# DLRM tower: order of the first-tile table split between ScalarE and VectorE, place of the hot group, and place of the second MLP layer

A Trainium2 kernel in raw Bass, reviewed for correctness before it was run.

## The reference

~~~python
import numpy as np
import jax
import jax.numpy as jnp
def _softmax(x, axis=-1):
    return jax.nn.softmax(x, axis=axis)
def _gelu(x):
    return jax.nn.gelu(x, approximate=True)
def _silu(x):
    return jax.nn.silu(x)
def _sigmoid(x):
    return jax.nn.sigmoid(x)
def _layernorm(x, axis=-1, eps=1e-05):
    m = jnp.mean(x, axis=axis, keepdims=True)
    v = jnp.var(x, axis=axis, keepdims=True)
    return (x - m) / jnp.sqrt(v + eps)
def _scatter_add(tgt, idx, src, axis=0):
    return tgt.at[idx].add(src)
def _segment_sum(src, seg, n):
    return jax.ops.segment_sum(src, seg, n)
kernel_name = 'mk_dlrm_tower_d1_rec_r8_537a46'
def setup_inputs(seed: int=0):
    np.random.seed(seed)
    _w = jnp.asarray
    def _rec_inputs():
        import jax
        import jax.numpy as jnp
        _tk = jax.random.key(seed)
        dense_ctx = jax.random.normal(jax.random.fold_in(_tk, 190), (2048, 16), jnp.float32)
        ids = jnp.stack([jax.random.randint(jax.random.fold_in(_tk, 200 + f), (2048,), 0, v, jnp.int32) for f, v in enumerate([1250, 1250, 1250, 12500, 12500, 1250, 1000, 1000, 12500, 12500, 1000, 12500, 12500, 1250, 12500, 12500, 1250, 1250, 1000, 1000, 1250, 1250, 1000, 1000, 1250, 1000, 1250, 1000, 1000, 1000, 1000, 1250])], axis=1)
        tbl_0 = 0.05 * jax.random.normal(jax.random.fold_in(_tk, 500 + 0), (1250, 256), jnp.float32)
        tbl_1 = 0.05 * jax.random.normal(jax.random.fold_in(_tk, 500 + 1), (1250, 256), jnp.float32)
        tbl_2 = 0.05 * jax.random.normal(jax.random.fold_in(_tk, 500 + 2), (1250, 256), jnp.float32)
        tbl_3 = 0.05 * jax.random.normal(jax.random.fold_in(_tk, 500 + 3), (12500, 256), jnp.float32)
        tbl_4 = 0.05 * jax.random.normal(jax.random.fold_in(_tk, 500 + 4), (12500, 256), jnp.float32)
        tbl_5 = 0.05 * jax.random.normal(jax.random.fold_in(_tk, 500 + 5), (1250, 256), jnp.float32)
        tbl_6 = 0.05 * jax.random.normal(jax.random.fold_in(_tk, 500 + 6), (1000, 256), jnp.float32)
        tbl_7 = 0.05 * jax.random.normal(jax.random.fold_in(_tk, 500 + 7), (1000, 256), jnp.float32)
        tbl_8 = 0.05 * jax.random.normal(jax.random.fold_in(_tk, 500 + 8), (12500, 256), jnp.float32)
        tbl_9 = 0.05 * jax.random.normal(jax.random.fold_in(_tk, 500 + 9), (12500, 256), jnp.float32)
        tbl_10 = 0.05 * jax.random.normal(jax.random.fold_in(_tk, 500 + 10), (1000, 256), jnp.float32)
        tbl_11 = 0.05 * jax.random.normal(jax.random.fold_in(_tk, 500 + 11), (12500, 256), jnp.float32)
        tbl_12 = 0.05 * jax.random.normal(jax.random.fold_in(_tk, 500 + 12), (12500, 256), jnp.float32)
        tbl_13 = 0.05 * jax.random.normal(jax.random.fold_in(_tk, 500 + 13), (1250, 256), jnp.float32)
        tbl_14 = 0.05 * jax.random.normal(jax.random.fold_in(_tk, 500 + 14), (12500, 256), jnp.float32)
        tbl_15 = 0.05 * jax.random.normal(jax.random.fold_in(_tk, 500 + 15), (12500, 256), jnp.float32)
        tbl_16 = 0.05 * jax.random.normal(jax.random.fold_in(_tk, 500 + 16), (1250, 256), jnp.float32)
        tbl_17 = 0.05 * jax.random.normal(jax.random.fold_in(_tk, 500 + 17), (1250, 256), jnp.float32)
        tbl_18 = 0.05 * jax.random.normal(jax.random.fold_in(_tk, 500 + 18), (1000, 256), jnp.float32)
        tbl_19 = 0.05 * jax.random.normal(jax.random.fold_in(_tk, 500 + 19), (1000, 256), jnp.float32)
        tbl_20 = 0.05 * jax.random.normal(jax.random.fold_in(_tk, 500 + 20), (1250, 256), jnp.float32)
        tbl_21 = 0.05 * jax.random.normal(jax.random.fold_in(_tk, 500 + 21), (1250, 256), jnp.float32)
        tbl_22 = 0.05 * jax.random.normal(jax.random.fold_in(_tk, 500 + 22), (1000, 256), jnp.float32)
        tbl_23 = 0.05 * jax.random.normal(jax.random.fold_in(_tk, 500 + 23), (1000, 256), jnp.float32)
        tbl_24 = 0.05 * jax.random.normal(jax.random.fold_in(_tk, 500 + 24), (1250, 256), jnp.float32)
        tbl_25 = 0.05 * jax.random.normal(jax.random.fold_in(_tk, 500 + 25), (1000, 256), jnp.float32)
        tbl_26 = 0.05 * jax.random.normal(jax.random.fold_in(_tk, 500 + 26), (1250, 256), jnp.float32)
        tbl_27 = 0.05 * jax.random.normal(jax.random.fold_in(_tk, 500 + 27), (1000, 256), jnp.float32)
        tbl_28 = 0.05 * jax.random.normal(jax.random.fold_in(_tk, 500 + 28), (1000, 256), jnp.float32)
        tbl_29 = 0.05 * jax.random.normal(jax.random.fold_in(_tk, 500 + 29), (1000, 256), jnp.float32)
        tbl_30 = 0.05 * jax.random.normal(jax.random.fold_in(_tk, 500 + 30), (1000, 256), jnp.float32)
        tbl_31 = 0.05 * jax.random.normal(jax.random.fold_in(_tk, 500 + 31), (1250, 256), jnp.float32)
        _rk = jax.random.fold_in(_tk, 7)
        W_top1 = 0.0441942 * jax.random.normal(jax.random.fold_in(_tk, 801), (512, 512), jnp.float32)
        W_top2 = 0.0441942 * jax.random.normal(jax.random.fold_in(_tk, 802), (512, 256), jnp.float32)
        W_top3 = 0.0625 * jax.random.normal(jax.random.fold_in(_tk, 803), (256, 1), jnp.float32)
        b_top1 = jnp.zeros((512,), jnp.float32)
        b_top2 = jnp.zeros((256,), jnp.float32)
        return (dense_ctx, ids, tbl_0, tbl_1, tbl_2, tbl_3, tbl_4, tbl_5, tbl_6, tbl_7, tbl_8, tbl_9, tbl_10, tbl_11, tbl_12, tbl_13, tbl_14, tbl_15, tbl_16, tbl_17, tbl_18, tbl_19, tbl_20, tbl_21, tbl_22, tbl_23, tbl_24, tbl_25, tbl_26, tbl_27, tbl_28, tbl_29, tbl_30, tbl_31, W_top1, b_top1, W_top2, b_top2, W_top3)
    dense_ctx, ids, tbl_0, tbl_1, tbl_2, tbl_3, tbl_4, tbl_5, tbl_6, tbl_7, tbl_8, tbl_9, tbl_10, tbl_11, tbl_12, tbl_13, tbl_14, tbl_15, tbl_16, tbl_17, tbl_18, tbl_19, tbl_20, tbl_21, tbl_22, tbl_23, tbl_24, tbl_25, tbl_26, tbl_27, tbl_28, tbl_29, tbl_30, tbl_31, W_top1, b_top1, W_top2, b_top2, W_top3 = _rec_inputs()
    def _L0_rec_setup():
        import jax, jax.numpy as jnp
        import numpy as np
        B, N, D = (1024, 32, 256)
        key = jax.random.key(seed)
        x = jax.random.normal(key, (B, N, D), dtype=jnp.float32)
        return {'x': x}
    _L0_rec_all = _L0_rec_setup()
    _L0_rec_in = {k: v for k, v in _L0_rec_all.items() if k in ()}
    del _L0_rec_all
    return {'dense_ctx': dense_ctx, 'ids': ids, 'tbl_0': tbl_0, 'tbl_1': tbl_1, 'tbl_2': tbl_2, 'tbl_3': tbl_3, 'tbl_4': tbl_4, 'tbl_5': tbl_5, 'tbl_6': tbl_6, 'tbl_7': tbl_7, 'tbl_8': tbl_8, 'tbl_9': tbl_9, 'tbl_10': tbl_10, 'tbl_11': tbl_11, 'tbl_12': tbl_12, 'tbl_13': tbl_13, 'tbl_14': tbl_14, 'tbl_15': tbl_15, 'tbl_16': tbl_16, 'tbl_17': tbl_17, 'tbl_18': tbl_18, 'tbl_19': tbl_19, 'tbl_20': tbl_20, 'tbl_21': tbl_21, 'tbl_22': tbl_22, 'tbl_23': tbl_23, 'tbl_24': tbl_24, 'tbl_25': tbl_25, 'tbl_26': tbl_26, 'tbl_27': tbl_27, 'tbl_28': tbl_28, 'tbl_29': tbl_29, 'tbl_30': tbl_30, 'tbl_31': tbl_31, 'W_top1': W_top1, 'b_top1': b_top1, 'W_top2': W_top2, 'b_top2': b_top2, 'W_top3': W_top3}
def reference(dense_ctx, ids, tbl_0, tbl_1, tbl_2, tbl_3, tbl_4, tbl_5, tbl_6, tbl_7, tbl_8, tbl_9, tbl_10, tbl_11, tbl_12, tbl_13, tbl_14, tbl_15, tbl_16, tbl_17, tbl_18, tbl_19, tbl_20, tbl_21, tbl_22, tbl_23, tbl_24, tbl_25, tbl_26, tbl_27, tbl_28, tbl_29, tbl_30, tbl_31, W_top1, b_top1, W_top2, b_top2, W_top3):
    import jax
    import jax.numpy as jnp
    def _L0_rec_ref(x):
        import jax, jax.numpy as jnp
        import numpy as np
        B, N, D = (1024, 32, 256)
        b, n, d = x.shape
        iu, ju = jnp.triu_indices(n, k=1)
        dots = jnp.einsum('bnd,bmd->bnm', x, x)
        return dots[:, iu, ju]
    e = jnp.stack([tbl_0[ids[:, 0]], tbl_1[ids[:, 1]], tbl_2[ids[:, 2]], tbl_3[ids[:, 3]], tbl_4[ids[:, 4]], tbl_5[ids[:, 5]], tbl_6[ids[:, 6]], tbl_7[ids[:, 7]], tbl_8[ids[:, 8]], tbl_9[ids[:, 9]], tbl_10[ids[:, 10]], tbl_11[ids[:, 11]], tbl_12[ids[:, 12]], tbl_13[ids[:, 13]], tbl_14[ids[:, 14]], tbl_15[ids[:, 15]], tbl_16[ids[:, 16]], tbl_17[ids[:, 17]], tbl_18[ids[:, 18]], tbl_19[ids[:, 19]], tbl_20[ids[:, 20]], tbl_21[ids[:, 21]], tbl_22[ids[:, 22]], tbl_23[ids[:, 23]], tbl_24[ids[:, 24]], tbl_25[ids[:, 25]], tbl_26[ids[:, 26]], tbl_27[ids[:, 27]], tbl_28[ids[:, 28]], tbl_29[ids[:, 29]], tbl_30[ids[:, 30]], tbl_31[ids[:, 31]]], axis=1)
    z = _L0_rec_ref(e)
    z = z.reshape(z.shape[0], -1)
    h = jnp.concatenate([z, dense_ctx], axis=1)
    h = jnp.maximum(h @ W_top1 + b_top1, 0.0)
    h = jnp.maximum(h @ W_top2 + b_top2, 0.0)
    y = h @ W_top3
    return y
_drawn_inputs = setup_inputs
def setup_inputs(seed=0):
    import zlib
    import numpy as np
    out = dict(_drawn_inputs(seed))
    spreads = {'b_top1': (0.0, 0.1), 'b_top2': (0.0, 0.1)}
    factors = {}
    for name, (base, spread) in spreads.items():
        noise = np.random.default_rng([zlib.crc32(name.encode()), seed]).standard_normal(out[name].shape)
        drawn = base * np.exp(spread * noise) if base else spread * noise
        out[name] = jnp.asarray(drawn.astype(out[name].dtype))
    for name, factor in factors.items():
        out[name] = (out[name] * factor).astype(out[name].dtype)
    return out
~~~

## The kernel before

This version passed the check below.

~~~python
from contextlib import ExitStack
import concourse.bass as bass
from concourse import mybir
F32 = mybir.dt.float32
BF16 = mybir.dt.bfloat16
I32 = mybir.dt.int32
ALU = mybir.AluOpType
ACT = mybir.ActivationFunctionType
P = 128
SQ = 32
FG = 4
HOTS = (2, 1)
HOT = max(HOTS)
PARTS = 3
RING = 3
def slot_order(table_rows):
    by_size = sorted(range(len(table_rows)), key=lambda f: (table_rows[f], -f))
    hot = sorted(by_size[:HOT])
    return hot + [f for f in range(len(table_rows)) if f not in hot]
def pick_order(fields, n_dense):
    n = len(fields)
    half = n // 2
    def row(slot_a, slot_b):
        a, b = sorted((fields[slot_a], fields[slot_b]))
        return a * (n - 1) - a * (a - 1) // 2 + b - a - 1
    order = []
    for j in range(n - 1):
        for k in range(1, half + 1):
            order.append(row(j, j + k) if j + k < n else row(j + k - n, j + 1))
    return order + [n * (n - 1) // 2 + d for d in range(n_dense)]
def dlrm_tower(nc, dense, ids, tables, fields, w1, b1, w2, b2, w3, out):
    B, N = ids.shape
    D = tables[0].shape[1]
    ND = dense.shape[1]
    F1, H1 = w1.shape
    H2 = w2.shape[1]
    TILES = B // P
    STEPS = TILES // 2
    DC = D // P
    NG = N // FG
    Q = P // SQ
    HALF = N // 2
    FC = F1 // P
    C1 = H1 // P
    C2 = H2 // P
    BLOCKS = 4
    BG = SQ // BLOCKS
    USES = NG + BLOCKS
    V = tables[fields[0]].shape[0]
    VC = -(-V // P)
    VP = V // VC
    assert USES % RING == 0 and HOT < FG and VP * VC == V
    assert all(tables[f].shape[0] == V for f in fields[:HOT])
    assert N == SQ and DC == 2 and ND == HALF and F1 == N * HALF and TILES % 2 == 0
    with ExitStack() as ctx:
        def sb(name, shape, dt=F32):
            return ctx.enter_context(nc.sbuf_tensor(name, shape, dt))
        def psum(name, shape):
            return ctx.enter_context(nc.psum_tensor(name, shape, F32))
        def sem(name):
            return ctx.enter_context(nc.semaphore(name))
        ids_all = sb("ids_all", [P, TILES, N], I32)
        ids_now = sb("ids_now", [P, 2, N], I32)
        rows = [sb(f"rows{u}", [P, N - HOTS[u], D]) for u in range(2)]
        turned = sb("turned", [P, DC, SQ, Q, N])
        blocks = sb("blocks", [P, SQ, N])
        squares = sb("squares", [P, N * N])
        picked = sb("picked", [P, 2, F1])
        feats = sb("feats", [P, FC, P])
        hid1 = sb("hid1", [P, C1, P])
        hid2 = sb("hid2", [P, C2, P])
        y_row = sb("y_row", [1, B])
        w1_sb = sb("w1_sb", [P, FC, H1])
        w2_sb = sb("w2_sb", [P, C1, H2])
        w3_sb = sb("w3_sb", [P, C2])
        b1_sb = sb("b1_sb", [P, C1])
        b2_sb = sb("b2_sb", [P, C2])
        ident = sb("ident", [P, P])
        hot_rest = sb("hot_rest", [VP, HOT, VC, D])
        hot_part = sb("hot_part", [VP, PARTS, HOT, VC, D], BF16)
        hot_ids = sb("hot_ids", [P, HOT])
        one_hot = sb("one_hot", [VP, 2, VC, HOT, P], BF16)
        row_int = sb("row_int", [VP, VC], I32)
        row_no = sb("row_no", [VP, VC])
        ring_ps = [psum(f"ring_ps{k}", [P, 2, FG, P]) for k in range(RING)]
        feat_ps = psum("feat_ps", [P, FC, P])
        hid1_ps = feat_ps
        hid2_ps = psum("hid2_ps", [P, FC, P])
        y_ps = hid2_ps[0:1, C2, :]
        ids_ps = hid2_ps[0:VP, 0:HOT, :]
        ids_first = sem("ids_first")
        ids_landed = sem("ids_landed")
        ids_copied = sem("ids_copied")
        weights_landed = sem("weights_landed")
        ident_zero = sem("ident_zero")
        ident_ready = sem("ident_ready")
        rows_landed = [[sem(f"rows_landed{u}_{g}") for g in range(NG)] for u in range(2)]
        ring_ready = sem("ring_ready")
        ring_moved = [sem("ring_moved_dve"), sem("ring_moved_act")]
        tables_landed = [sem(f"tables_landed{h}") for h in range(HOT)]
        row_ints_made = sem("row_ints_made")
        row_nos_made = sem("row_nos_made")
        parts_made_act = sem("parts_made_act")
        parts_made_dve = sem("parts_made_dve")
        hot_ids_made = sem("hot_ids_made")
        ids_turned = sem("ids_turned")
        one_hot_made = sem("one_hot_made")
        squared = sem("squared")
        pairs_picked = sem("pairs_picked")
        dense_landed = [sem(f"dense_landed{u}") for u in range(2)]
        feat_ready = sem("feat_ready")
        feat_moved = sem("feat_moved")
        hid1_ready = sem("hid1_ready")
        hid1_moved = sem("hid1_moved")
        hid2_ready = sem("hid2_ready")
        hid2_moved = sem("hid2_moved")
        y_ready = sem("y_ready")
        y_moved = sem("y_moved")
        y_stored = sem("y_stored")
        flat = squares[:]
        pairs = bass.AP(flat.tensor, flat.offset + 1, [list(flat.ap[0]), [N + 1, N - 1], [1, HALF]])
        block = ctx.enter_context(nc.Block())
        def groups(first, u):
            return [1, 2, 3, 4, 0, *range(5, NG)] if first and u == 0 else list(range(NG))
        def cold_slots(g, u):
            return range(max(g * FG, HOTS[u]), (g + 1) * FG)
        def steps(eng, body):
            body(0, True, False)
            with eng.Fori(1, STEPS - 1) as i:
                body(i, False, False)
            body(STEPS - 1, False, True)
        N_WEIGHTS = 5
        @block.sync
        def _(sp):
            ids_t = ids.rearrange("(t p) f -> p t f", p=P)
            sp.dma_start(ids_now[:], ids_t[:, 0:2, :]).then_inc(ids_first, 16)
            sp.dma_start(ids_all[:], ids_t).then_inc(ids_landed, 16)
            sp.wait_ge(rows_landed[0][1], 16 * FG)
            for h in range(HOT):
                sp.dma_start(hot_rest[:, h, :, :], tables[fields[h]].rearrange("(p c) d -> p c d", c=VC)).then_inc(tables_landed[h], 16)
            sp.wait_ge(rows_landed[0][3], 16 * FG)
            sp.dma_start(w1_sb[:], w1.rearrange("(c p) n -> p c n", p=P)).then_inc(weights_landed, 16)
            sp.dma_start(w2_sb[:], w2.rearrange("(c p) n -> p c n", p=P)).then_inc(weights_landed, 16)
            with nc.allow_non_contiguous_dma(reason="a bias column for each partition, a few hundred elements"):
                sp.dma_start(b1_sb[:], b1.rearrange("(c p) -> p c", p=P)).then_inc(weights_landed, 16)
                sp.dma_start(b2_sb[:], b2.rearrange("(c p) -> p c", p=P)).then_inc(weights_landed, 16)
                sp.dma_start(w3_sb[:], w3.rearrange("(c p) a -> p (c a)", p=P)).then_inc(weights_landed, 16)
            def body(i, first, last):
                for u in range(2):
                    if not first:
                        sp.wait_ge(feat_ready, i * 2 + (u - 1))
                    sp.dma_start(picked[:, u, F1 - ND:], dense[bass.ds(i * (2 * P) + u * P, P), :]).then_inc(dense_landed[u], 16)
            steps(sp, body)
            sp.wait_ge(y_moved, TILES)
            sp.dma_start(out.rearrange("b a -> a b"), y_row[:]).then_inc(y_stored, 16)
            sp.wait_ge(y_stored, 16)
        @block.gpsimd
        def _(pool):
            pool.memset(ident[:], 0.0).then_inc(ident_zero, 1)
            pool.wait_ge(ident_zero, 1)
            pool.affine_select(out=ident[:], in_=ident[:], compare_op=ALU.not_equal, fill=1.0, base=0,
                               pattern=[[-1, P]], channel_multiplier=1).then_inc(ident_ready, 1)
            pool.iota(row_int[:], [[1, VC]], base=0, channel_multiplier=VC).then_inc(row_ints_made, 1)
            pool.wait_ge(ids_first, 16)
            def body(i, first, last):
                if not first:
                    ids_count = [pool.snap(i * 2 + (u - 1)) for u in range(2)]
                    turn_count = [pool.snap(i * (4 * USES) + (u - 2) * (2 * USES) + 2 * NG) for u in range(2)]
                    for count in ids_count + turn_count:
                        pool.compute_val(count)
                for u in range(2):
                    if not first:
                        pool.wait_ge(ids_first, 16)
                        pool.wait_ge(ids_copied, ids_count[u])
                        pool.wait_ge(ring_ready, turn_count[u])
                    for g in groups(first, u):
                        for f in cold_slots(g, u):
                            pool.indirect_dma_start(
                                rows[u][:, f - HOTS[u], :], None, tables[fields[f]],
                                bass.IndirectOffsetOnAxis(ap=ids_now[:, u, fields[f]:fields[f] + 1], axis=0),
                            ).then_inc(rows_landed[u][g], 16)
            steps(pool, body)
        @block.tensor
        def _(pe):
            def ring_free(i, u, first, use):
                if not (first and u == 0 and use < RING):
                    for moved in ring_moved:
                        pe.wait_ge(moved, i * (2 * USES) + (u * USES + use + 1 - RING))
            def look_up(u, bank, c):
                for h in range(HOTS[u]):
                    for v in range(VC):
                        for part in range(PARTS):
                            pe.matmul(bank[:, h, :], hot_part[:, part, h, v, c * P:(c + 1) * P],
                                      one_hot[:, u, v, h, :], start=(v == 0 and part == 0),
                                      stop=(v == VC - 1 and part == PARTS - 1))
            def turn(i, u, first, use, g):
                ring_free(i, u, first, use)
                bank = [ring_ps[use % RING][:, c, :, :] for c in range(DC)]
                cold = cold_slots(g, u)
                if g == 0:
                    if first and u == 0:
                        pe.wait_ge(parts_made_act, 2 * HOT)
                        pe.wait_ge(parts_made_dve, 2 * HOT)
                    pe.wait_ge(one_hot_made, i * 2 + (u + 1))
                    for c in range(DC):
                        look_up(u, bank[c], c)
                pe.wait_ge(rows_landed[u][g], i * (16 * len(cold)) + 16 * len(cold))
                for c in range(DC):
                    for f in cold:
                        last = pe.transpose(bank[c][:, f - g * FG, :], rows[u][:, f - HOTS[u], c * P:(c + 1) * P], ident[:])
                    last.then_inc(ring_ready, 1)
            def dot(i, u, first, b):
                if b == 0:
                    for moved in ring_moved:
                        pe.wait_ge(moved, i * (2 * USES) + (u * USES + NG))
                ring_free(i, u, first, NG + b)
                for g in range(BG):
                    product = ring_ps[(NG + b) % RING][:, g // FG, g % FG, :]
                    for c in range(DC):
                        x = turned[:, c, b * BG + g, :, :].rearrange("p q f -> p (q f)")
                        last = pe.matmul(product, x, x, start=(c == 0), stop=(c == DC - 1))
                    if g % FG == FG - 1:
                        last.then_inc(ring_ready, 1)
            def turn_ids(n, slot, first_tile):
                pe.wait_ge(hot_ids_made, n + 1)
                if not isinstance(n, int) or n > 0:
                    if first_tile:
                        pe.wait_ge(one_hot_made, 1)
                    else:
                        pe.wait_ge(y_moved, n - 1)
                for h in range(HOTS[slot]):
                    last = pe.transpose(ids_ps[:, h, :], hot_ids[:, h:h + 1].to_broadcast([P, VP]), ident[:])
                last.then_inc(ids_turned, 1)
            def feature(n, v, landed, first_tile):
                pe.wait_ge(pairs_picked, n + 1)
                pe.wait_ge(dense_landed[v], landed)
                if not first_tile:
                    pe.wait_ge(hid1_moved, n * C1)
                for c in range(FC):
                    last = pe.transpose(feat_ps[:, c, :], picked[:, v, c * P:(c + 1) * P], ident[:])
                last.then_inc(feat_ready, 1)
            def layer1(n, first_tile):
                if first_tile:
                    pe.wait_ge(weights_landed, 16 * N_WEIGHTS)
                pe.wait_ge(feat_moved, n + 1)
                for m in range(C1):
                    for c in range(FC):
                        last = pe.matmul(hid1_ps[:, m, :], w1_sb[:, c, m * P:(m + 1) * P], feats[:, c, :],
                                         start=(c == 0), stop=(c == FC - 1))
                last.then_inc(hid1_ready, 1)
            def layer2(n, last=False):
                pe.wait_ge(hid1_moved, n * C1 + C1)
                if last:
                    pe.wait_ge(y_moved, n)
                else:
                    pe.wait_ge(one_hot_made, n + 2)
                for m in range(C2):
                    for c in range(C1):
                        last = pe.matmul(hid2_ps[:, m, :], w2_sb[:, c, m * P:(m + 1) * P], hid1[:, c, :],
                                         start=(c == 0), stop=(c == C1 - 1))
                last.then_inc(hid2_ready, 1)
            def layer3(n):
                pe.wait_ge(hid2_moved, n * C2 + C2)
                for c in range(C2):
                    last = pe.matmul(y_ps, w3_sb[:, c:c + 1], hid2[:, c, :], start=(c == 0), stop=(c == C2 - 1))
                last.then_inc(y_ready, 1)
            pe.wait_ge(ident_ready, 1)
            turn_ids(0, 0, True)
            def body(i, first, last):
                for u in range(2):
                    before = i * 2 + (u - 1)
                    mlp = not (first and u == 0)
                    first_mlp = first and u == 1
                    for use, g in enumerate(groups(first, u)):
                        turn(i, u, first, use, g)
                        if mlp and use == 0:
                            feature(before, 1 - u, i * 16 + u * 16, first_mlp)
                        if mlp and use == 2:
                            layer1(before, first_mlp)
                    if mlp:
                        layer2(before)
                    dot(i, u, first, 0)
                    if mlp:
                        layer3(before)
                    dot(i, u, first, 1)
                    if not (last and u == 1):
                        turn_ids(before + 2, 1 - u, first and u == 0)
                    dot(i, u, first, 2)
                    dot(i, u, first, 3)
            steps(pe, body)
            feature(TILES - 1, 1, STEPS * 16, False)
            layer1(TILES - 1, False)
            layer2(TILES - 1, last=True)
            layer3(TILES - 1)
        def move_turned(eng, copy, c, i, u, use, g):
            eng.wait_ge(ring_ready, i * (4 * USES) + (u * 2 * USES + 2 * use + 1 + c))
            copy(turned[:, c, :, :, g * FG:(g + 1) * FG],
                 ring_ps[use % RING][:, c, :, :].rearrange("p f (q g) -> p g q f", q=Q)).then_inc(ring_moved[c], 1)
        def move_dots(eng, copy, moved, quarters, i, u, b):
            eng.wait_ge(ring_ready, i * (4 * USES) + (u * 2 * USES + 2 * (NG + b) + 2))
            for q in quarters:
                part = slice(q * SQ, (q + 1) * SQ)
                last = copy(blocks[part, b * BG:(b + 1) * BG, :],
                            ring_ps[(NG + b) % RING][part, :, :, q * N:(q + 1) * N].rearrange("p a g f -> p (a g) f"))
            last.then_inc(moved, 1)
        @block.vector
        def _(dve):
            def move_y(n):
                dve.wait_ge(y_ready, n + 1)
                dve.tensor_copy(y_row[:, bass.ds(n * P, P)], y_ps).then_inc(y_moved, 1)
            def find_ids(n, slot, copied):
                if copied:
                    dve.wait_ge(ids_copied, n - 1)
                if not isinstance(n, int) or n > 0:
                    dve.wait_ge(ids_turned, n)
                for h in range(HOTS[slot]):
                    f = fields[h]
                    last = dve.tensor_copy(hot_ids[:, h:h + 1], ids_now[:, slot, f:f + 1])
                last.then_inc(hot_ids_made, 1)
            def make_one_hot(n, slot):
                dve.wait_ge(ids_turned, n + 1)
                for v in range(VC):
                    last = dve.tensor_scalar(one_hot[:, slot, v, 0:HOTS[slot], :], ids_ps[:, 0:HOTS[slot], :], row_no[:, v:v + 1], None, ALU.is_equal)
                last.then_inc(one_hot_made, 1)
            def split(h):
                dve.wait_ge(parts_made_act, 2 * h + 1)
                dve.tensor_tensor(hot_rest[:, h], hot_rest[:, h], hot_part[:, 0, h], ALU.subtract).then_inc(parts_made_dve, 1)
                dve.wait_ge(parts_made_act, 2 * h + 2)
                dve.tensor_tensor(hot_part[:, 2, h], hot_rest[:, h], hot_part[:, 1, h], ALU.subtract).then_inc(parts_made_dve, 1)
            dve.wait_ge(row_ints_made, 1)
            dve.tensor_copy(row_no[:], row_int[:]).then_inc(row_nos_made, 1)
            dve.wait_ge(ids_first, 16)
            find_ids(0, 0, False)
            dve.wait_ge(row_nos_made, 1)
            make_one_hot(0, 0)
            def body(i, first, last):
                for u in range(2):
                    n = i * 2 + u
                    if not (last and u == 1):
                        find_ids(n + 1, 1 - u, not (first and u == 0))
                    for use, g in enumerate(groups(first, u)):
                        move_turned(dve, dve.tensor_copy, 0, i, u, use, g)
                        if first and u == 0 and 1 <= use < 1 + HOT:
                            split(use - 1)
                    if not last:
                        if first and u == 0:
                            dve.wait_ge(ids_landed, 16)
                        dve.tensor_copy(ids_now[:, u, :], ids_all[:, bass.ds(i * 2 + (u + 2), 1), :].rearrange("p a f -> p (a f)")).then_inc(ids_copied, 1)
                    for b in range(BLOCKS):
                        move_dots(dve, dve.tensor_copy, ring_moved[0], range(0, Q // 2), i, u, b)
                        if b == 0 and not (first and u == 0):
                            move_y(i * 2 + (u - 1))
                        if b == 1 and not (last and u == 1):
                            make_one_hot(n + 1, 1 - u)
                    for moved in ring_moved:
                        dve.wait_ge(moved, i * (2 * USES) + (u + 1) * USES)
                    dve.transpose(squares[:].rearrange("p (j i) -> p j i", j=N),
                                  blocks[:].rearrange("p s j -> p j s")).then_inc(squared, 1)
                    dve.wait_ge(squared, i * 2 + (u + 1))
                    if not first:
                        dve.wait_ge(feat_ready, i * 2 + (u - 1))
                    dve.tensor_copy(picked[:, u, 0:F1 - ND].rearrange("p (j k) -> p j k", k=HALF),
                                    pairs).then_inc(pairs_picked, 1)
            steps(dve, body)
            move_y(TILES - 1)
        @block.scalar
        def _(act):
            def move_feature(n):
                act.wait_ge(feat_ready, n + 1)
                act.copy(feats[:], feat_ps[:]).then_inc(feat_moved, 1)
            def relu1(n):
                act.wait_ge(hid1_ready, n + 1)
                for m in range(C1):
                    act.activation(hid1[:, m, :], hid1_ps[:, m, :], ACT.Relu, bias=b1_sb[:, m:m + 1]).then_inc(hid1_moved, 1)
            def relu2(n):
                act.wait_ge(hid2_ready, n + 1)
                for m in range(C2):
                    act.activation(hid2[:, m, :], hid2_ps[:, m, :], ACT.Relu, bias=b2_sb[:, m:m + 1]).then_inc(hid2_moved, 1)
            def split(h):
                act.wait_ge(tables_landed[h], 16)
                act.copy(hot_part[:, 0, h], hot_rest[:, h]).then_inc(parts_made_act, 1)
                act.wait_ge(parts_made_dve, 2 * h + 1)
                act.copy(hot_part[:, 1, h], hot_rest[:, h]).then_inc(parts_made_act, 1)
            def body(i, first, last):
                for u in range(2):
                    before = i * 2 + (u - 1)
                    mlp = not (first and u == 0)
                    for use, g in enumerate(groups(first, u)):
                        move_turned(act, act.copy, 1, i, u, use, g)
                        if first and u == 0 and 1 <= use < 1 + HOT:
                            split(use - 1)
                        if mlp and use == 0:
                            move_feature(before)
                        if mlp and use == 2:
                            relu1(before)
                    if mlp:
                        relu2(before)
                        act.wait_ge(squared, before + 1)
                    for b in range(BLOCKS):
                        move_dots(act, act.copy, ring_moved[1], range(Q // 2, Q), i, u, b)
            steps(act, body)
            move_feature(TILES - 1)
            relu1(TILES - 1)
            relu2(TILES - 1)
def kernel(**inputs):
    import numpy as _np
    import concourse.bacc as _bacc
    from concourse import mybir as _mybir
    from concourse.bass_utils import run_bass_kernel_spmd as _run
    nc = _bacc.Bacc("TRN2", target_bir_lowering=False, num_devices=1)
    n_tables = sum(name.startswith("tbl_") for name in inputs)
    laid = {name: _np.ascontiguousarray(a) for name, a in inputs.items()}
    fields = slot_order([laid[f"tbl_{f}"].shape[0] for f in range(n_tables)])
    laid["W_top1"] = _np.ascontiguousarray(laid["W_top1"][pick_order(fields, laid["dense_ctx"].shape[1])])
    arrays = {f"in_{name}": a for name, a in laid.items()}
    arg = {
        name: nc.dram_tensor(f"in_{name}", a.shape, _mybir.dt.from_np(a.dtype), kind="ExternalInput").ap()
        for name, a in laid.items()
    }
    n_samples = laid["ids"].shape[0]
    out = nc.dram_tensor("out_0", (n_samples, 1), _mybir.dt.float32, kind="ExternalOutput").ap()
    dlrm_tower(nc, arg["dense_ctx"], arg["ids"], [arg[f"tbl_{f}"] for f in range(n_tables)], fields,
               arg["W_top1"], arg["b_top1"], arg["W_top2"], arg["b_top2"], arg["W_top3"], out)
    r = _run(nc, [arrays], core_ids=[0])
    return r.results[0]["out_0"]
~~~

## The change

The three-way bf16 split of the two SBUF-resident tables is interleaved across both tables, one piece after each of uses 1 to 4 of the first tile, so that ScalarE and VectorE each alternate between the two tables. The hot group of the first tile moves one use later (`HOT_USE = 5`) so that all four pieces are done when the one-hot matmuls need them. Layer 2 and its ReLU move into the loop over groups. In the very last tile they run one group earlier, to shorten the tail.

~~~diff
--- before.py
+++ after.py
@@ -10,8 +10,9 @@
 SQ = 32
 FG = 4
 HOTS = (2, 1)
 HOT = max(HOTS)
+HOT_USE = 5
 PARTS = 3
 RING = 3
 def slot_order(table_rows):
     by_size = sorted(range(len(table_rows)), key=lambda f: (table_rows[f], -f))
@@ -120,9 +121,9 @@
         flat = squares[:]
         pairs = bass.AP(flat.tensor, flat.offset + 1, [list(flat.ap[0]), [N + 1, N - 1], [1, HALF]])
         block = ctx.enter_context(nc.Block())
         def groups(first, u):
-            return [1, 2, 3, 4, 0, *range(5, NG)] if first and u == 0 else list(range(NG))
+            return [*range(1, HOT_USE + 1), 0, *range(HOT_USE + 1, NG)] if first and u == 0 else list(range(NG))
         def cold_slots(g, u):
             return range(max(g * FG, HOTS[u]), (g + 1) * FG)
         def steps(eng, body):
             body(0, True, False)
@@ -270,16 +271,17 @@
                 for u in range(2):
                     before = i * 2 + (u - 1)
                     mlp = not (first and u == 0)
                     first_mlp = first and u == 1
+                    layer2_use = NG - 2 if last and u == 1 else NG - 1
                     for use, g in enumerate(groups(first, u)):
                         turn(i, u, first, use, g)
                         if mlp and use == 0:
                             feature(before, 1 - u, i * 16 + u * 16, first_mlp)
                         if mlp and use == 2:
                             layer1(before, first_mlp)
-                    if mlp:
-                        layer2(before)
+                        if mlp and use == layer2_use:
+                            layer2(before)
                     dot(i, u, first, 0)
                     if mlp:
                         layer3(before)
                     dot(i, u, first, 1)
@@ -321,13 +323,13 @@
                 dve.wait_ge(ids_turned, n + 1)
                 for v in range(VC):
                     last = dve.tensor_scalar(one_hot[:, slot, v, 0:HOTS[slot], :], ids_ps[:, 0:HOTS[slot], :], row_no[:, v:v + 1], None, ALU.is_equal)
                 last.then_inc(one_hot_made, 1)
-            def split(h):
-                dve.wait_ge(parts_made_act, 2 * h + 1)
-                dve.tensor_tensor(hot_rest[:, h], hot_rest[:, h], hot_part[:, 0, h], ALU.subtract).then_inc(parts_made_dve, 1)
-                dve.wait_ge(parts_made_act, 2 * h + 2)
-                dve.tensor_tensor(hot_part[:, 2, h], hot_rest[:, h], hot_part[:, 1, h], ALU.subtract).then_inc(parts_made_dve, 1)
+            def split(k):
+                part, h = divmod(k, HOT)
+                dve.wait_ge(parts_made_act, k + 1)
+                dve.tensor_tensor((hot_rest[:, h], hot_part[:, 2, h])[part], hot_rest[:, h], hot_part[:, part, h],
+                                  ALU.subtract).then_inc(parts_made_dve, 1)
             dve.wait_ge(row_ints_made, 1)
             dve.tensor_copy(row_no[:], row_int[:]).then_inc(row_nos_made, 1)
             dve.wait_ge(ids_first, 16)
             find_ids(0, 0, False)
@@ -339,9 +341,9 @@
                     if not (last and u == 1):
                         find_ids(n + 1, 1 - u, not (first and u == 0))
                     for use, g in enumerate(groups(first, u)):
                         move_turned(dve, dve.tensor_copy, 0, i, u, use, g)
-                        if first and u == 0 and 1 <= use < 1 + HOT:
+                        if first and u == 0 and 1 <= use <= 2 * HOT:
                             split(use - 1)
                     if not last:
                         if first and u == 0:
                             dve.wait_ge(ids_landed, 16)
@@ -375,27 +377,30 @@
             def relu2(n):
                 act.wait_ge(hid2_ready, n + 1)
                 for m in range(C2):
                     act.activation(hid2[:, m, :], hid2_ps[:, m, :], ACT.Relu, bias=b2_sb[:, m:m + 1]).then_inc(hid2_moved, 1)
-            def split(h):
-                act.wait_ge(tables_landed[h], 16)
-                act.copy(hot_part[:, 0, h], hot_rest[:, h]).then_inc(parts_made_act, 1)
-                act.wait_ge(parts_made_dve, 2 * h + 1)
-                act.copy(hot_part[:, 1, h], hot_rest[:, h]).then_inc(parts_made_act, 1)
+            def split(k):
+                part, h = divmod(k, HOT)
+                if part == 0:
+                    act.wait_ge(tables_landed[h], 16)
+                else:
+                    act.wait_ge(parts_made_dve, h + 1)
+                act.copy(hot_part[:, part, h], hot_rest[:, h]).then_inc(parts_made_act, 1)
             def body(i, first, last):
                 for u in range(2):
                     before = i * 2 + (u - 1)
                     mlp = not (first and u == 0)
                     for use, g in enumerate(groups(first, u)):
                         move_turned(act, act.copy, 1, i, u, use, g)
-                        if first and u == 0 and 1 <= use < 1 + HOT:
+                        if first and u == 0 and 1 <= use <= 2 * HOT:
                             split(use - 1)
                         if mlp and use == 0:
                             move_feature(before)
                         if mlp and use == 2:
                             relu1(before)
+                        if mlp and use == (NG - 2 if last and u == 1 else NG - 1):
+                            relu2(before)
                     if mlp:
-                        relu2(before)
                         act.wait_ge(squared, before + 1)
                     for b in range(BLOCKS):
                         move_dots(act, act.copy, ring_moved[1], range(Q // 2, Q), i, u, b)
             steps(act, body)
~~~

## The check

The check is the build for the chip, then a run in the instruction-level simulator with its race detector on. The run must end, and the outputs must be finite and agree with the reference within bounds. The ways it can end:

A. it passes
B. a data race: two accesses to the same memory (SBUF, PSUM or DRAM) that nothing orders, a PSUM bank conflict among them
C. a semaphore race: a wait that different increments can meet, or an increment or clear that is not ordered with a wait and can change what the wait sees
D. deadlock or hang: instructions wait on each other for ever, whether the build finds the cycle, the simulator stops, or the run times out
E. NaN or inf turns up in an output or on the way
F. wrong values: finite, but they differ from the reference by more than the check allows
G. a read of memory that was never written or still holds another tile's data, or an access out of bounds
H. the build refuses the kernel: no space, an operand or instruction that the hardware rules do not allow, or a check of the builder such as low-precision accumulation
I. the chip stops the program with an error

## The review, before the run

**Split handshake, first tile only.** With `HOT = 2`, `divmod(k, HOT)` gives (part, h) = (0,0), (0,1), (1,0), (1,1). Both engines call `split(use - 1)` under `1 <= use <= 2 * HOT`, so k runs 0 to 3 after uses 1 to 4.
- `parts_made_act` is raised only by ScalarE, in order, reaching k+1 at piece k. VectorE waits for `k + 1`.
- `parts_made_dve` is raised only by VectorE. ScalarE pieces 2 and 3 wait for `h + 1`, that is 1 and 2, which are VectorE pieces 0 and 1. Those pieces wrote the remainders that ScalarE is about to round.
- PE waits for `2 * HOT` = 4 on both semaphores, and each totals exactly 4.

**Same-engine read after write on `hot_rest`.** VectorE piece 2 reads `hot_rest[:, 0]`, which VectorE piece 0 wrote. The Trainium skill's "VectorE: DVE Perf Modes" page says program order alone does not make this safe. Here `parts_made_act >= 3` comes from ScalarE piece 2, which itself waited for `parts_made_dve >= 1`, so the write is complete. Piece 3 is covered the same way through 4 and 2.

**New overlaps.** All pairs touch disjoint slices:
- ScalarE piece 1 (`hot_rest[:, 1]` to `hot_part[:, 0, 1]`) beside VectorE piece 0 (`hot_rest[:, 0]`, `hot_part[:, 0, 0]`).
- ScalarE piece 2 (`hot_rest[:, 0]` to `hot_part[:, 1, 0]`) beside VectorE piece 1 (`hot_rest[:, 1]`, `hot_part[:, 0, 1]`).
- ScalarE piece 3 (table 1) beside VectorE piece 2 (table 0).

The in-place subtraction waits for ScalarE's read of the same table. The table DMA reaches VectorE through `tables_landed[h]` and then `parts_made_act`.

**Deadlock around the hot group.** `groups` now yields [1,2,3,4,5,0,6,7], so group 0 is use 5. PE blocks there until piece 3 is done. Both engines run piece 3 after moving use 4, and PE has issued use 4 already. PE's `ring_free` for use 4 needs two moves and for use 5 needs three (use 2), all before piece 3. The table loads wait only on `rows_landed[0][1]`, the first group gathered. At use 4 the group would have stalled; at 5 it does not.

**Ring and gather order.** Pool, PE, VectorE and ScalarE all iterate the same `groups(first, u)`. `rows_landed` is per group and `ring_ready` is counted by use, so permuting groups leaves the counts alone. `ids_now` is rewritten after VectorE waits on use 7; PE has passed the `rows_landed` wait of every group by then.

**Layer 2 placement.** For all but the last tile, `use == NG - 1` after `turn` is the old position, on PE and ScalarE alike. In tile 15, PE runs `turn` 6, `layer2(14)`, `turn` 7, and ScalarE runs move 6, `relu2(14)`, move 7.
- `layer2(14)` needs `hid1_moved >= 60`, from `relu1(14)` at use 2, and `one_hot_made >= 16`, made in tile 14 and already required by group 0 of tile 15.
- `turn` 7 needs five moves, all before `relu2`. Dot 0 needs eight moves, and ScalarE reaches the eighth after `hid2_ready`.
- `hid2_ps` shares its bank with `ids_ps` and `y_ps`. The last VectorE readers are `move_y(13)` and `make_one_hot(15)` in tile 14, both behind `one_hot_made >= 16`. `relu2(13)` finished before `layer3(13)`. No turn step between layer 2 and layer 3 touches that bank.
- `hid2` was last read by `layer3(13)`, earlier in PE order than `layer2(14)`.

**Use 5 bank.** The lookup lands in `ring_ps[2]` instead of `ring_ps[1]`. Each lookup group starts with `start=True` and finishes before the next in its bank, so accumulation is unaffected.

**Numerics and build.** The pieces are still high, middle and low of the same fp32 value, with the same dtypes and shapes. The tuple index on `part` selects the right destination: remainder for 0, third part for 1. No allocation changes.

**Least trusted place.** The split handshake deserves the least trust, because ScalarE may now run one increment ahead of VectorE's wait. Each semaphore has a single in-order producer, as `ring_ready` already does, so the threshold still names one increment.

Chances: A 93%, B 2%, C 1%, D 2%, E 0.3%, F 0.7%, G 0.4%, H 0.4%, I 0.2%.

Forecast: A

## The result

The version passed the check.

## Which parts matter

Each of these was run through the same check:

- the change without its part at lines 325 to 343 (from `def split(h):`) of the kernel before: failed with a data race ("RaceCondition: Single-core race (core 0) / READ(hot_rest) without proper synchronization with prior op WRITE(hot_rest) which is DVE instruction #15, but this READ is only synchronized with DVE instructions through #3. / Prior Instruction I-2440 : DVE TensorTensor wait:S[parts_made_act]>=1 out=[dt.float32@hot_rest_set:[[4096, 125], [1, 2048]]] in=[dt.float32@hot_rest_set:[[4096, 125], [1, 2048]], dt.bfloat16@hot_part_set:[[12288, 125], [1, 2048]]] op=AluOpType.subtract  update:S[parts_made_dve]++1")
- the change without its part at lines 379 to 383 (from `def split(h):`) of the kernel before: was refused by the build ("IndexError: list index out of range /   line 404, in _: steps(act, body) /   line 129, in steps: body(0, True, False)")

## Why

**Split handshake.** VectorE piece 2 executes `ALU.subtract` on `hot_rest[:, 0]`, which VectorE piece 0 overwrote. VectorE's program order alone does not guarantee that read, and the code orders it by a semaphore path. Piece 2 waits `dve.wait_ge(parts_made_act, k + 1)` with k = 2, so it needs 3. The third increment is ScalarE's piece 2, and that piece sits behind `act.wait_ge(parts_made_dve, h + 1)` with h = 0. The path runs from VectorE piece 0 through ScalarE piece 2 to VectorE piece 2. Table 1 has the same path, with counts 2 and 4.

The first run with a part left out decides this point. It keeps ScalarE's interleaved order but restores VectorE's table-by-table order, and it fails with a data race on `hot_rest`. The printed prior write is a VectorE subtract with `wait:S[parts_made_act]>=1`. By the code, the next VectorE reader of that slice is the old second subtract, behind `dve.wait_ge(parts_made_act, 2 * h + 2)`.

In the old ScalarE order, count 2 meant "middle piece of table 0 made", and making it required VectorE's first subtract. In the new order, count 2 means "high piece of table 1 made", and ScalarE makes that without waiting for VectorE's subtract. The number is still reached, but it no longer carries the dependency. The same mismatch would also let VectorE read `hot_part[:, 1, 0]` too early, although the message printed is about `hot_rest`.

The second run restores only ScalarE's old `split(h)`. The calls still pass `use - 1` from 0 to 3, and `tables_landed` has `HOT` = 2 entries, so indexing it with 2 fits the `IndexError`. This shows that the definition and the calls belong together. It says nothing about ordering on the machine.

**The other accesses to the tables.** ScalarE's part 0 copy waits for `tables_landed[h]`. The in-place subtract of each table waits for the ScalarE read of that table (counts 1 and 2). PE waits for `2 * HOT` = 4 on both semaphores, and each reaches exactly 4.

**Place of the hot group.** With `HOT_USE = 5` the order is 1, 2, 3, 4, 5, 0, 6, 7, so group 0 is use 5. Piece 3 follows the move of use 4, whose `ring_ready` PE has already raised.

Had `HOT_USE` been 4, group 0 would be use 4. On PE, the wait for 4 on both parts semaphores comes before use 4's transposes and their `ring_ready`. On VectorE and ScalarE, the move of use 4 comes before piece 3. Each side would wait for the other for ever. This is not run.

**Layer 2.** For every tile but the last, `use == NG - 1` leaves the order as it was. In tile 15, `layer2(14)` needs `hid1_moved` of 14·4 + 4 = 60, reached by `relu1(14)` at use 2. It also needs `one_hot_made` of 16, which group 0 of that tile already required. That wait also puts it behind VectorE's last reads of the shared `hid2_ps` bank.

On ScalarE, `relu2` after move 6 waits for `hid2_ready`, which PE raises before turn 7. Turn 7's own ring wait needs this tile's moves no further than use 4. `act.wait_ge(squared, before + 1)` still stands before the dot moves that overwrite `blocks`.

**Not settled.** No run isolates `HOT_USE` or the layer 2 placement. For those, the passing run of the whole and the counts above are the evidence. Whether the kernel became faster is not shown.

## On a chip

No run on a chip is shown. The code orders the split and the `hid2_ps` bank by semaphores rather than by expected timing, so the argument for those two does not rest on the simulator's timings. Real durations, and whether the reordering saves time, remain open.

## The review in hindsight

The forecast was right. The deciding step was the paragraph "Same-engine read after write on `hot_rest`". It did not stop at checking that the counts were reachable. It followed `parts_made_act >= 3` back to ScalarE piece 2 and from there to `parts_made_dve >= 1`. The run with VectorE's old order fails on `hot_rest` with the first subtract as the prior write, and by the code the reader is the second subtract, so the review was looking at the place that mattered.

One sentence was too weak: "At use 4 the group would have stalled; at 5 it does not." With the group at use 4, PE would wait for piece 3 before raising use 4's `ring_ready`, and piece 3 comes after the move that needs it. That is a deadlock by the code (not run), so `HOT_USE > 2 * HOT` is a condition for correctness that no assert states.

The closing remark that ScalarE "may now" run an increment ahead describes something that the old order already allowed at one wait. In the old order too, ScalarE could go from its second copy to table 1's first while VectorE had not yet passed its wait for 2.

## What to carry to other kernels

When two engines share a counting semaphore and one engine's work is reordered, redo the table of which count stands for which piece on both sides. A wait can still be met and yet no longer carry the dependency, as the run with only VectorE's part left out showed. For a read after write on VectorE itself, look for a semaphore path from the write to the read, on VectorE's own semaphore or through another engine. The Trainium skill's page "VectorE: DVE Perf Modes" states that back-to-back order does not make such a read safe.
